# A change to a kernel

A Trainium2 kernel in raw Bass. Each change is traced through the code before it is run; then its result is given, and at the end why.

## The inputs

From the reference program:

~~~python
kernel_name = 'mk_seq_preln_d1_jaxref_r8_5cc6df'
_drawn_inputs = setup_inputs
def setup_inputs(seed: int=0):
    np.random.seed(seed)
    _w = jnp.asarray
    def _L0_attn_setup():
        import jax, jax.numpy as jnp
        import numpy as np
        HEADS = 16
        DIM_HEAD = 64
        ROT_DIM = 32
        SCALE = DIM_HEAD ** (-0.5)
        def _rope(x):
            n = x.shape[2]
            inv_freq = 1.0 / 10000.0 ** (jnp.arange(0, ROT_DIM, 2, dtype=jnp.float32) / ROT_DIM)
            ang = jnp.arange(n, dtype=jnp.float32)[:, None] * inv_freq[None, :]
            cos, sin = (jnp.cos(ang), jnp.sin(ang))
            x_rot, x_pass = (x[..., :ROT_DIM], x[..., ROT_DIM:])
            x1 = x_rot[..., 0::2]
            x2 = x_rot[..., 1::2]
            y1 = x1 * cos - x2 * sin
            y2 = x2 * cos + x1 * sin
            y = jnp.stack([y1, y2], axis=-1).reshape(x_rot.shape)
            return jnp.concatenate([y, x_pass], axis=-1)
        key = jax.random.key(seed)
        ks = jax.random.split(key, 5)
        b, n, d = (4, 256, 128)
        inner = HEADS * DIM_HEAD
        return {'queries': jax.random.normal(ks[0], (b, n, d), jnp.float32), 'Wq': jax.random.normal(ks[1], (d, inner), jnp.float32) * d ** (-0.5), 'Wkv': jax.random.normal(ks[2], (d, 2 * inner), jnp.float32) * d ** (-0.5), 'Wout': jax.random.normal(ks[3], (inner, d), jnp.float32) * inner ** (-0.5), 'bout': jnp.zeros((d,), jnp.float32)}
    _L0_attn_in = _L0_attn_setup()
    def _L0_ffn_setup():
        import jax, jax.numpy as jnp
        import numpy as np
        D_MODEL, D_FF, RANK = (128, 512, 32)
        B, S = (4, 512)
        key = jax.random.key(seed)
        ks = jax.random.split(key, 7)
        return {'x': jax.random.normal(ks[0], (B, S, D_MODEL), dtype=jnp.float32), 'U1': jax.random.normal(ks[1], (D_MODEL, RANK), dtype=jnp.float32) * 0.02, 'V1': jax.random.normal(ks[2], (RANK, D_FF), dtype=jnp.float32) * 0.02, 'b1': jnp.zeros((D_FF,), dtype=jnp.float32), 'U2': jax.random.normal(ks[3], (D_FF, RANK), dtype=jnp.float32) * 0.02, 'V2': jax.random.normal(ks[4], (RANK, D_MODEL), dtype=jnp.float32) * 0.02, 'b2': jnp.zeros((D_MODEL,), dtype=jnp.float32)}
    _L0_ffn_in = _L0_ffn_setup()
    _d = {'L0_attn_queries': _L0_attn_in['queries'], 'L0_attn_Wq': _L0_attn_in['Wq'], 'L0_attn_Wkv': _L0_attn_in['Wkv'], 'L0_attn_Wout': _L0_attn_in['Wout'], 'L0_attn_bout': _L0_attn_in['bout'], 'L0_ffn_U1': _L0_ffn_in['U1'], 'L0_ffn_V1': _L0_ffn_in['V1'], 'L0_ffn_b1': _L0_ffn_in['b1'], 'L0_ffn_U2': _L0_ffn_in['U2'], 'L0_ffn_V2': _L0_ffn_in['V2'], 'L0_ffn_b2': _L0_ffn_in['b2']}
    _x0 = _d['L0_attn_queries']
    _d['L0_attn_queries'] = jax.random.normal(jax.random.fold_in(jax.random.key(seed), 1), (4, 1024, 128), dtype=_x0.dtype)
    del _x0
    return _d
def setup_inputs(seed=0):
    import zlib
    import numpy as np
    out = dict(_drawn_inputs(seed))
    spreads = {'L0_attn_bout': (0.0, 0.1), 'L0_ffn_b1': (0.0, 0.8), 'L0_ffn_b2': (0.0, 0.336)}
    factors = {'L0_ffn_U1': 8.0, 'L0_ffn_V1': 8.0, 'L0_ffn_U2': 8.0, 'L0_ffn_V2': 8.0}
    for name, (base, spread) in spreads.items():
        noise = np.random.default_rng([zlib.crc32(name.encode()), seed]).standard_normal(out[name].shape)
        drawn = base * np.exp(spread * noise) if base else spread * noise
        out[name] = jnp.asarray(drawn.astype(out[name].dtype))
    for name, factor in factors.items():
        out[name] = (out[name] * factor).astype(out[name].dtype)
    return out
~~~

## The kernel

This version passes the check below. Parts that the changes do not touch are left out, as marked.

~~~python
from contextlib import ExitStack
import numpy as np
import concourse.bass as bass
from concourse import mybir
from concourse.alu_op_type import AluOpType as ALU
ACT = mybir.ActivationFunctionType
AX = mybir.AxisListType.X
F32, F16, BF16 = mybir.dt.float32, mybir.dt.float16, mybir.dt.bfloat16
B, N, D = 4, 1024, 128
HEADS, DH, ROT = 16, 64, 32
FF, RANK = 512, 32
P = 128
TILES = B * N // P
KT = N // P
GH = 4
GROUPS = B * HEADS // GH
GPB = HEADS // GH
QW = 256
SLOTS = GH * N // QW
VW = 2 * DH + 1
VP = VW + 1
WSCALE = 16.0
MSCALE = 4096.0
EXP_SCALE = DH ** -0.5 / (WSCALE * WSCALE)
EPS = 1e-5
UNITS = 16
HALF = 8
FOLDS = 4
# ... lines 29 to 39 stand in the diff
    out = []
    for k in range(SLOTS):
# ... lines 42 to 47 stand in the diff
                    out.append((k, s, kind, (chunk, half)))
            if (k, s) in MAX_AT and not (last and k == SLOTS - 1):
                out += [(k, s, "max", (MAX_AT.index((k, s)), half)) for half in range(2)]
    return out
# ... lines 52 to 55 left out
class Iteration:
    def __init__(self, i, first=False, last=False):
        self.i, self.first, self.last = i, first, last
# ... lines 59 to 62 left out
    def at(self, k, s):
# ... lines 64 to 67 left out
def build(nc, x_d, wq_d, wkv_d, wout_d, bout_d, u1_d, v1_d, b1_d, u2_d, v2_d, b2_d, rope_d, ident_d, out_d):
    with ExitStack() as ctx:
        def sb(name, shape, dt):
            return ctx.enter_context(nc.sbuf_tensor(name, shape, dt))
        def pb(name, shape, dt):
            return ctx.enter_context(nc.psum_tensor(name, shape, dt))
        def sem(name):
            return ctx.enter_context(nc.semaphore(name))
        X = sb("X", [P, TILES, D], F32)
        XT = sb("XT", [P, 2, B * N], F16)
        WQK = sb("WQK", [P, 2, 2, 3, HEADS * ROT], F16)
        WV = sb("WV", [P, 2, HEADS * DH], F16)
        WO = sb("WO", [P, HEADS * DH // P, D], F32)
        ROPE = sb("ROPE", [P, 2, N], F32)
        IDENT = sb("IDENT", [P, P], F32)
        IDENT16 = sb("IDENT16", [P, P], F16)
        BO = sb("BO", [P, D], F32)
        B2 = sb("B2", [P, D], F32)
# ... lines 86 to 94 stand in the diff
        KL1 = QK[:, :, 1, :]
        QHL = QK[:, :, 2, :]
        QHM = QK[:, :, 3, :]
        V = sb("V", [P, GH, KT * VP], F16)
        STAGE = sb("STAGE", [P, 4, 2, N], F16)
        KS, QS = STAGE[:, 0:2, :, :], STAGE[:, 2:4, :, :]
        VS = sb("VS", [P, GH, KT * VP], F16)
# ... lines 102 to 105 left out
        PR = sb("PR", [P, 4, 1024], F16)
# ... lines 107 to 110 left out
        OG = sb("OG", [P, 2, KT, P], F32)
        OT = sb("OT", [P, N], F32)
        MS = sb("MS", [P, 2, HALF // 2, N], F16)
        MN = sb("MN", [P, 2, KT], F16)
        ST = sb("ST", [P, TILES, 6], F32)
        MV = sb("MV", [P, TILES, 2], F32)
        VE = sb("VE", [P, TILES], F32)
# ... lines 118 to 129 stand in the diff
        xt_made, xt_hi, xt_lo = sem("xt_made"), sem("xt_hi"), sem("xt_lo")
        w_hi, w_lo, w_swap, set_up, bias_in = sem("w_hi"), sem("w_lo"), sem("w_swap"), sem("set_up"), sem("bias_in")
        tile_made = sem("tile_made")
        rot_read, rot_sum, rot_hi, rot_lo = sem("rot_read"), sem("rot_sum"), sem("rot_hi"), sem("rot_lo")
        pass_hi, pass_lo, v_hi, v_lo = sem("pass_hi"), sem("pass_lo"), sem("v_hi"), sem("v_lo")
        turned, added, max_row = sem("turned"), sem("added"), sem("max_row")
        handed = [sem(f"handed{h}") for h in range(GH)]
        v_handed = [sem(f"v_handed{h}") for h in range(GH)]
# ... lines 138 to 149 stand in the diff
        def freed(kind, args, it):
            if kind == "proj":
                w, c, t = args
                g = it.i + 1
                if t in ("rot", "swap"):
                    return rot_read, g * 8 + ("qk".index(w) * 2 + c) * 2 + (t == "swap") + 1
# ... lines 156 to 161 stand in the diff
            nth = (it.i * 2 - chunk) * 2 + half + 1
            return (turned if kind == "turn" else added), nth
        def before(it, n):
            if n >= 2:
                return it.tiles[n - 2][2:], it
# ... lines 167 to 172 stand in the diff
            if w == "v":
                for r in range(2):
                    rows = bass.ds(b * N + (2 * c + r) * P, P)
                    cols = bass.ds(gi * GH * DH, GH * DH)
                    for n, (xp, wp) in enumerate(((0, 0), (0, 1), (1, 0))):
                        mm = e.matmul(T[bank][:, r * 256:(r + 1) * 256], XT[:, xp, rows], WV[:, wp, cols],
                                      start=(n == 0), stop=(n == 2))
            else:
                rows, cols = bass.ds(b * N + c * 512, 512), bass.ds(gi * GH * ROT, GH * ROT)
                kind = ("rot", "swap", "pass").index(t)
                for n, (xp, wp) in enumerate(((0, 0), (0, 1), (1, 0))):
                    mm = e.matmul(T[bank][:, :], WQK[:, "qk".index(w), wp, kind, cols], XT[:, xp, rows],
                                  start=(n == 0), stop=(n == 2))
            mm.then_inc(tile_made, 1)
        def max_tile(e, head, side, half, bank):
            if half == 0:
                e.wait_ge(max_found, 2 * head + 2)
            for j in range(4):
                mm = e.matmul(T[bank][DH:DH + 1, j * P:(j + 1) * P], MN[:, side, half * 4 + j:half * 4 + j + 1],
                              IDENT16[:, :], start=True, stop=True)
            mm.then_inc(tile_made, 1)
        def turn_tile(e, chunk, half, bank):
            for j in range(4):
                mm = e.transpose(T[bank][:, j * P:(j + 1) * P], OG[:, chunk, half * 4 + j, :], IDENT[:, :])
            mm.then_inc(tile_made, 1)
        def out_tile(e, chunk, half, bank, pair):
            for j in range(4):
                q = half * 4 + j
# ... lines 201 to 206 stand in the diff
                e.wait_ge(*freed(kind0, args0, it0))
                bank = n % 2
                if kind == "proj":
# ... lines 210 to 215 stand in the diff
                    turn_tile(e, chunk, half, bank)
                else:
                    chunk, half = args
                    e.wait_ge(*freed("turn", (chunk, 1), it))
                    out_tile(e, chunk, half, bank, ((it.i - chunk) % GPB) * 2 + chunk)
        def pe_scores(e, it, k, s):
            n, h, quarter = it.slot(k), k // 4, k % 4
            if quarter == 0 and s == 0:
                e.wait_ge(max_row, (it.i * GH + h) * 2 + 2)
            wait(e, exped, 4 * n + s - 1)
            for kk in range(2):
                keys = slice((2 * s + kk) * P, (2 * s + kk + 1) * P)
                rows = slice(quarter * QW, (quarter + 1) * QW)
                e.matmul(S[s % 2][:, kk, :], KHH[:, h, keys], QHL[:, h, rows], start=True, stop=False)
                mm = e.matmul(S[s % 2][:, kk, :], KL1[0:DH + 1, h, keys], QHM[0:DH + 1, h, rows],
                              start=False, stop=True)
            mm.then_inc(scored, 1)
        def pe_values(e, n, k, s, fills):
            qt, half, h, bank = s % 2, s // 2, (k % SLOTS) // 4, k % 2
# ... lines 235 to 290 left out
        def act_rot(e, args, g):
            w, c, _ = args
            st, nth = (QS, KS)["qk".index(w)], "qk".index(w) * 2 + c
            e.wait_ge(rot_sum, g * 4 + nth + 1)
            if nth == 0:
                for h in range(GH):
                    wait(e, handed[h], HAND * g)
            e.activation(st[:, 0, 0, c * 512:(c + 1) * 512], YR[:, :], ACT.Copy).then_inc(rot_hi, 1)
        def act_max(e, head, place, half, made, bank):
# ... lines 300 to 305 stand in the diff
                if kind == "proj":
                    act_tile(e, kind, args, made, it.i + 1, bank)
                elif kind == "max":
# ... lines 309 to 314 stand in the diff
            for n, kind, args in it.back(k, s, 3):
                if kind == "proj" and args[2] == "swap":
                    act_rot(e, args, it.i + 1)
        def act_copy_out(e, n, k):
            e.wait_ge(pv_done, 2 * n + 2)
            wait(e, normed, n - 1)
            e.activation(OS[:, k % 2, :, :], O[k % 2][:, :, 0:VW], ACT.Copy).then_inc(o_copied, 1)
        def act_unit(e, u, half, place_u):
# ... lines 323 to 326 left out
            e.activation(MS[:, (place_u // HALF) % 2, q, c * 512:(c + 1) * 512], M[place_u % 2][:, :], ACT.Copy,
                         scale=-1.0 / MSCALE).then_inc(unit_copied, 1)
# ... lines 329 to 343 left out
        def dve_tile(e, kind, args, made, g, bank):
# ... lines 345 to 357 left out
            else:
                e.wait_ge(v_hi, g * 4 + c + 1)
                vs = VS[:, :, :].rearrange("p h (t v) -> p h t v", v=VP)
                for r in range(2):
                    src = T[bank][:, r * 256:(r + 1) * 256].rearrange("p (h d) -> p h d", d=DH)
                    tt = e.tensor_tensor(vs[:, :, 2 * c + r, DH:2 * DH], src, vs[:, :, 2 * c + r, 0:DH], ALU.subtract)
                tt.then_inc(v_lo, 1)
        def dve_tiles(e, it, k, s):
            for n, kind, args in it.back(k, s, 1):
# ... lines 367 to 378 stand in the diff
                e.wait_ge(unit_copied, (half + 1) * HALF)
            for level in ((0,), (1, 2), (3,))[part]:
                w = N // 2 >> level
                if level:
                    e.wait_ge(folded, half * FOLDS + level)
                e.tensor_tensor(ms[:, :, 0:w], ms[:, :, 0:w], ms[:, :, w:2 * w], ALU.min).then_inc(folded, 1)
            if part == 2:
# ... lines 386 to 388 left out
        def dve_rest(e, n, k, pair):
            buf = (2 * k + pair) % 4
            e.wait_ge(exped, 4 * n + 2 * pair + 2)
            e.tensor_tensor(PR[:, buf, :], PF[:, buf, :], PF[:, buf, :].bitcast(BF16)[:, 1:2048:2],
                            ALU.subtract).then_inc(rest_made, 1)
        def dve_slot(e, it, k):
# ... lines 395 to 400 stand in the diff
                    dve_rest(e, n, k, 0)
                for part in range(3):
                    place_u = 4 * k + s + LEAD - 2 - part
                    if place_u % HALF == HALF - 1 and not (it.last and place_u >= GH * UNITS):
                        place = place_u // HALF
                        dve_fold(e, it.i * (GH * UNITS // HALF) + place, place, part)
        def pool_sum(e, args, g):
            w, c, _ = args
            nth = g * 4 + "qk".index(w) * 2 + c
# ... lines 410 to 412 left out
        def pool_rot(e, args, g):
            w, c, _ = args
            st, nth = (QS, KS)["qk".index(w)], "qk".index(w) * 2 + c
            cols = slice(c * 512, (c + 1) * 512)
            e.wait_ge(rot_hi, g * 4 + nth + 1)
            e.tensor_tensor(st[:, 1, 0, cols], YR[:, :], st[:, 0, 0, cols], ALU.subtract).then_inc(rot_lo, 1)
        def pool_norm(e, n, k):
            h, side, q = (k % SLOTS) // 4, k % 2, (k % 4) * 2
            e.wait_ge(o_copied, n + 1)
            wait(e, normed, n)
            e.tensor_tensor(ON[:, :, :], OS[:, side, :, 0:DH], OS[:, side, :, DH:2 * DH], ALU.add).then_inc(o_sum, 1)
            e.tensor_tensor(RS[:, :, :], OS[:, side, :, 2 * DH:VW], MINUS_ONE[:, :, :], ALU.pow).then_inc(o_sum, 1)
# ... lines 425 to 430 stand in the diff
                    if kind == "proj" and args[2] == "swap":
                        pool_sum(e, args, it.i + 1)
                for n, kind, args in it.back(k, s, 4):
                    if kind == "proj" and args[2] == "swap":
                        pool_rot(e, args, it.i + 1)
                if s == 2 and (not it.first or k >= 2):
                    if k - 2 == 0 and not it.first:
                        e.wait_ge(*freed("turn", (0, 1), Iteration(it.i - 1)))
# ... lines 439 to 444 stand in the diff
                sp.dma_start(V[:, h, :], VS[:, h, :]).then_inc(v_handed[h], 16)
                return
            for t in range(2):
                top, low = slice(32 * t, 32 * t + 32), slice(DH + 32 * t, DH + 32 * t + 32)
                sp.dma_start(QK[top, h, 0:2, :], STAGE[rows, 0:2, t, :]).then_inc(handed[h], 16)
                sp.dma_start(QK[top, h, 2:4, :], STAGE[rows, 2:3, t, :].broadcast_to([32, 2, N])).then_inc(handed[h], 16)
                sp.dma_start(QK[low, h, 0:3:2, :], STAGE[rows, 0:4:3, t, :]).then_inc(handed[h], 16)
        def sp_iteration(sp, it):
            for what, h in HAND_ORDER:
# ... lines 454 to 462 left out
                else:
                    sp.wait_ge(scored, (it.i - (h == GH - 1)) * 64 + 16 * h + 16)
                hand_over(sp, what, h)
        block = ctx.enter_context(nc.Block())
        def loop(e, body):
            body(e, Iteration(0, first=True))
            with e.Fori(1, GROUPS - 1) as i:
                body(e, Iteration(i))
# ... lines 471 to 477 stand in the diff
        def _(sp):
            xr = x_d.rearrange("b (t p) d -> p (b t) d", p=P)
            sp.dma_start(X[:, 0:KT, :], xr[:, 0:KT, :]).then_inc(x_in[0], 16)
            sp.dma_start(IDENT[:, :], ident_d).then_inc(rope_in, 16)
            sp.dma_start(WRAW[:, 1:3, :], wkv_d.rearrange("p (a n) -> p a n", a=2)).then_inc(w_in, 16)
            sp.dma_start(ROPE[:, :, :], rope_d.rearrange("p (a n) -> p a n", a=2)).then_inc(rope_in, 16)
            for b in range(1, B):
                sp.dma_start(X[:, b * KT:(b + 1) * KT, :], xr[:, b * KT:(b + 1) * KT, :]).then_inc(x_in[b], 16)
# ... lines 486 to 492 left out
            for h in range(GH):
                hand_over(sp, "v", h)
            loop(sp, sp_iteration)
            for c in range(FC):
                sp.wait_ge(f_out, c + 1)
                sp.dma_start(out_d.rearrange("b (t p) d -> p (b t) d", p=P)[:, 4 * c:4 * c + 4, :],
                             X[:, 4 * c:4 * c + 4, :]).then_inc(stored, 16)
# ... lines 500 to 512 stand in the diff
            pool.memset(VS[:, :, :].rearrange("p h (t v) -> p h t v", v=VP)[:, :, :, 2 * DH:VP], WSCALE).then_inc(set_up, 1)
            pool.wait_ge(rope_in, 32)
            pool.tensor_copy(IDENT16[:, :], IDENT[:, :]).then_inc(set_up, 1)
            for w in range(2):
                pool.wait_ge(w_lo, 2 * w + 1)
                pair = WQK[:, w, :, 0, :].rearrange("p a (n e) -> p a n e", e=2)
                swap = WQK[:, w, :, 1, :].rearrange("p a (n e) -> p a n e", e=2)
                pool.tensor_scalar(swap[:, :, :, 0], pair[:, :, :, 1], -1.0, None, ALU.mult).then_inc(w_swap, 1)
                pool.tensor_copy(swap[:, :, :, 1], pair[:, :, :, 0]).then_inc(w_swap, 1)
            for args in PROJ:
                if args[2] == "pass":
# ... lines 524 to 531 stand in the diff
                    xs = X[:, b * KT + t, :]
                    tt = pool.tensor_tensor(xs, xs, BO[:, :], ALU.add)
                tt.then_inc(bias_in, 1)
            def body(e, it):
                for k in range(SLOTS):
                    pool_slot(e, it, k)
# ... lines 538 to 544 stand in the diff
            act.dma_start(BO[:, :], bout_d.rearrange("(a n) -> a n", a=1).broadcast_to([P, D])).then_inc(small_in, 16)
# ... lines 546 to 554 stand in the diff
                    for kind, d0 in ((0, 0), (2, ROT)):
                        act.activation(WQK[:, w, 0, kind, :].rearrange("p (h d) -> p h d", d=ROT),
                                       src[:, :, d0:d0 + ROT], ACT.Copy, scale=WSCALE).then_inc(w_hi, 1)
                else:
                    act.activation(WV[:, 0, :], WRAW[:, 2, :], ACT.Copy, scale=WSCALE).then_inc(w_hi, 1)
            def xt_part(c):
                act.wait_ge(xt_made, c + 1)
                act.activation(XT[:, 0, c * 512:(c + 1) * 512], S[c % 2][:, :, :].rearrange("p a b -> p (a b)"),
                               ACT.Copy).then_inc(xt_hi, 1)
# ... lines 564 to 583 left out
                    act_slot(e, it, k)
            loop(act, body)
            act_copy_out(act, END - 2, SLOTS - 2)
            act_copy_out(act, END - 1, SLOTS - 1)
# ... lines 588 to 603 stand in the diff
                pe.wait_ge(xn_made, c // 2 + 1)
                if c == 0:
                    pe.wait_ge(rope_in, 32)
                wait(pe, xt_lo, c - 1)
                for j in range(4):
                    mm = pe.transpose(S[c % 2][:, :, :].rearrange("p a b -> p (a b)")[:, j * P:(j + 1) * P],
                                      XN[:, c * 4 + j, :], IDENT[:, :])
                mm.then_inc(xt_made, 1)
            turn_x(0)
            turn_x(1)
            pe.wait_ge(xt_lo, 2)
            pe.wait_ge(w_swap, 4)
            pe.wait_ge(w_lo, 5)
            pre = Iteration(-1)
            for n, args in enumerate(PROJ):
                if n >= 2:
                    pe.wait_ge(*freed("proj", PROJ[n - 2], pre))
# ... lines 621 to 627 stand in the diff
            for u in range(LEAD):
                if u % UNITS == 0:
                    pe.wait_ge(handed[u // UNITS], HAND)
                wait(pe, unit_copied, u - 1)
                unit = u % UNITS
                pe.matmul(M[u % 2][:, :], QHL[:, u // UNITS, (unit // 2) * P:(unit // 2 + 1) * P],
                          KHH[:, u // UNITS, (unit % 2) * 512:(unit % 2 + 1) * 512],
# ... lines 635 to 639 left out
            pe.wait_ge(xt_lo, 8)
            def body(e, it):
                for k in range(SLOTS):
                    if k == 4 and it.first:
                        e.wait_ge(wo_in, 16)
                    pe_slot(e, it, k)
# ... lines 646 to 651 stand in the diff
                kind, args = lastit.tiles[half - 2][2:]
                pe.wait_ge(*freed(kind, args, lastit))
                turn_tile(pe, 1, half, half)
# ... lines 655 to 699 stand in the diff
                for t in range(t0, t1):
                    bs = dve.bn_stats(ST[:, t, :], X[:, t, :])
                bs.then_inc(s1, 1)
                dve.wait_ge(s1, base + 1)
                for t in range(t0, t1):
                    ba = dve.bn_aggr(MV[:, t, :], ST[:, t, :])
                ba.then_inc(s2, 1)
                dve.wait_ge(s2, base + 1)
                dve.tensor_scalar(VE[:, t0:t1], MV[:, t0:t1, 1], EPS, None, ALU.add).then_inc(var_eps, 1)
            def ln_apply(t0, t1, s):
                for t in range(t0, t1):
                    ts = dve.tensor_scalar(XN[:, t, :], X[:, t, :], MV[:, t, 0:1], RSTD[:, t:t + 1],
                                           ALU.subtract, ALU.mult)
                ts.then_inc(s, 1)
# ... lines 714 to 747 left out
            for half in range(2):
                for part in range(3):
                    dve_fold(dve, half, half, part)
            def body(e, it):
# ... lines 752 to 757 stand in the diff
            for half in range(2):
# ... lines 759 to 788 stand in the diff
    both = [np.tile(np.repeat(f(ang).T, 2, axis=0), (GH, 1)) for f in (np.cos, np.sin)]
    return np.ascontiguousarray(np.concatenate(both, axis=1).astype(np.float32))
ROPE_TABLE = rope_table()
IDENTITY = np.eye(P, dtype=np.float32)
_INS = ["L0_attn_queries", "L0_attn_Wq", "L0_attn_Wkv", "L0_attn_Wout", "L0_attn_bout", "L0_ffn_U1", "L0_ffn_V1",
        "L0_ffn_b1", "L0_ffn_U2", "L0_ffn_V2", "L0_ffn_b2"]
def kernel(**inputs):
# ... lines 796 to 800 left out
    args = [nc.dram_tensor(n, a.shape, mybir.dt.from_np(a.dtype), kind="ExternalInput").ap() for n, a in arrays.items()]
    args.append(nc.dram_tensor("out", (B, N, D), F32, kind="ExternalOutput").ap())
# ... lines 803 to 805 left out
~~~

## The check

Each version is built for the chip and then run in the instruction-level simulator with its race detector on. The run must end, and the outputs must be finite and agree with the reference within bounds. A version can fail by a data race, a semaphore race, a deadlock, NaN or inf, wrong values, a read of memory that it has not written, or a refusal by the build. The simulator fills memory that was never written with NaN and refuses most reads of bytes that still belong to an earlier tile.

## Change 1, to the kernel above

~~~diff
--- before.py
+++ after.py
@@ -29,11 +29,16 @@
 HAND = 6 * 16
 PV_LAG = 5
 LEAD = 24
+CHUNK = 4
+FC = TILES // CHUNK
+EARLY = (B - 1) * KT // CHUNK
 PROJ_AT = [(3, 3), (4, 0), (4, 1), (4, 3), (5, 0), (5, 1), (5, 3), (6, 0), (6, 1), (6, 3), (7, 0), (7, 3),
            (8, 0), (8, 1), (8, 3), (9, 0)]
 PROJ = [(w, c, t) for w in "qk" for c in range(2) for t in ("rot", "swap", "pass")] + [("v", c, "v") for c in range(4)]
 OUT_AT = {(4, 2): ("turn", 1, 0), (5, 2): ("turn", 1, 1), (6, 2): ("out", 1, 0), (8, 2): ("out", 1, 1),
           (12, 0): ("turn", 0, 0), (12, 2): ("turn", 0, 1), (13, 0): ("out", 0, 0), (13, 2): ("out", 0, 1)}
+TURN_X_AT = [(c + 2, 1) for c in range(EARLY)]
+DOWN_AT = [(c + 3, 0) for c in range(EARLY)]
 MAX_AT = [(3, 2), (7, 2), (11, 2), (15, 2)]
 HAND_ORDER = [("qk", 3), ("v", 3), ("qk", 0), ("qk", 1), ("v", 0), ("v", 1), ("qk", 2), ("v", 2)]
 def tiles_of(first, last):
@@ -42,6 +47,10 @@
         for s in range(4):
             if (k, s) in PROJ_AT and not last:
                 out.append((k, s, "proj", PROJ[PROJ_AT.index((k, s))]))
+            if last and (k, s) in TURN_X_AT:
+                out.append((k, s, "turn_x", TURN_X_AT.index((k, s))))
+            if last and (k, s) in DOWN_AT:
+                out.append((k, s, "down", DOWN_AT.index((k, s))))
             if (k, s) in OUT_AT:
                 kind, chunk, half = OUT_AT[k, s]
                 if not (first and chunk == 1):
@@ -86,9 +95,12 @@
         B1 = sb("B1", [P, FF // P], F32)
         B1R = sb("B1R", [FF // P, P], F32)
         U1 = sb("U1", [P, RANK], F32)
-        V1 = sb("V1", [RANK, FF], F32)
+        V1 = sb("V1", [3 * RANK, FF], F32)
         U2 = sb("U2", [P, FF // P, RANK], F32)
-        V2 = sb("V2", [RANK, D], F32)
+        V2 = sb("V2", [2 * RANK, D], F32)
+        U1P = sb("U1P", [P, 2, 3, RANK], F16)
+        V1P = sb("V1P", [3 * RANK, FF], F16)
+        U2P = sb("U2P", [P, FF // P, 2, RANK], F16)
         WRAW = sb("WRAW", [P, 3, HEADS * DH], F32)
         QK = sb("QK", [P, GH, 4, N], F16)
         KHH = QK[:, :, 0, :]
@@ -118,12 +130,16 @@
         MINUS_HALF = sb("MINUS_HALF", [P, TILES], F32)
         RSTD = sb("RSTD", [P, TILES], F32)
         XN = PF[:, :, :].rearrange("p a (t d) -> p (a t) d", d=D)
-        XT2, PT2, QT2, _ = (QK[:, h, :, :].rearrange("p a b -> p (a b)").bitcast(F32) for h in range(GH))
-        HG, HG2 = (STAGE[:, a:a + 2, :, :].rearrange("p a b c -> p (a b c)").bitcast(F32) for a in (0, 2))
+        XN2 = WRAW[:, :, :].rearrange("p a (t d) -> p (a t) d", d=D)
+        DOWN = STAGE[:, 0:2, :, :].rearrange("p a b c -> p (a b c)")
+        H = [QK[:, h, :, :].rearrange("p a b -> p (a b)").bitcast(F32) for h in range(2)]
+        HR = [QK[:, 2, 2 * a:2 * a + 2, :].rearrange("p a b -> p (a b)") for a in range(2)]
+        QT = QK[:, 3, :, :].rearrange("p a b -> p (a b)").bitcast(F32)
         S = [pb(f"S{n}", [P, 2, QW], F32) for n in range(2)]
         M = [pb(f"M{n}", [P, 512], F32) for n in range(2)]
         O = [pb(f"O{n}", [P, 2, 256], F32) for n in range(2)]
         T = [pb(f"TILE{n}", [P, 512], F32) for n in range(2)]
+        HB = [s[:, :, :].rearrange("p a b -> p (a b)") for s in S] + [m[:, :] for m in M]
         x_in = [sem(f"x_in{b}") for b in range(B)]
         w_in, wo_in, small_in, rope_in = sem("w_in"), sem("wo_in"), sem("small_in"), sem("rope_in")
         stats, aggr, var_eps, rstd, xn_made = (sem(n) for n in ("stats", "aggr", "var_eps", "rstd", "xn_made"))
@@ -138,12 +154,14 @@
         unit_made, unit_copied, folded, max_found = (sem(n) for n in ("unit_made", "unit_copied", "folded", "max_found"))
         scored, exped, rest_made = sem("scored"), sem("exped"), sem("rest_made")
         pv_done, o_copied, o_sum, normed = sem("pv_done"), sem("o_copied"), sem("o_sum"), sem("normed")
-        f_stats, f_aggr, f_xn = sem("f_stats"), sem("f_aggr"), sem("f_xn")
-        f_turn, f_xt, f_p, f_pc, f_h, f_g, f_q, f_qc, f_y, f_out = (
-            sem(f"f_{n}") for n in ("turn", "xt", "p", "pc", "h", "g", "q", "qc", "y", "out"))
-        f_bias, stored = sem("f_bias"), sem("stored")
+        f_w_hi, f_w_lo, f_stats, f_aggr, f_xn = (sem(f"f_{n}") for n in ("w_hi", "w_lo", "stats", "aggr", "xn"))
+        f_xt_hi, f_xt_lo, f_down_hi, f_down_lo = (sem(f"f_{n}") for n in ("xt_hi", "xt_lo", "down_hi", "down_lo"))
+        f_h, f_gelu, f_rest, f_q, f_qt, f_y, f_out, f_bias = (
+            sem(f"f_{n}") for n in ("h", "gelu", "rest", "q", "qt", "y", "out", "bias"))
+        stored = sem("stored")
         powers_set = sem("powers_set")
         b1_turned, b1_copied = sem("b1_turned"), sem("b1_copied")
+        SMALL = 10 * 16
         def wait(e, s, value):
             if not (isinstance(value, int) and value <= 0):
                 e.wait_ge(s, value)
@@ -156,6 +174,10 @@
                 if t == "pass":
                     return pass_lo, g * 4 + "qk".index(w) * 2 + c + 1
                 return v_lo, g * 4 + c + 1
+            if kind == "turn_x":
+                return f_xt_lo, args + 1
+            if kind == "down":
+                return f_down_lo, args + 1
             if kind == "max":
                 return max_row, (it.i * GH + 1 + args[0]) * 2 + args[1] + 1
             chunk, half = args
@@ -167,6 +189,8 @@
             if it.first:
                 return [("proj", PROJ[-2 + n]), ("max", (-1, n))][1], it
             return Iteration(it.i - 1).tiles[n - 2][2:], Iteration(it.i - 1)
+        def normalised(t):
+            return XN2[:, t, :] if t < EARLY * CHUNK else XN[:, t - EARLY * CHUNK, :]
         def proj_tile(e, args, g, bank):
             w, c, t = args
             gi, b = g % GPB, g // GPB
@@ -201,6 +225,20 @@
                 mm = e.matmul(T[bank][:, j * P:(j + 1) * P], OT[:, q * P:(q + 1) * P], WO[:, pair, :],
                               start=True, stop=True)
             mm.then_inc(tile_made, 1)
+        def turn_x_tile(e, c, bank):
+            e.wait_ge(f_xn, c + 1)
+            for j in range(CHUNK):
+                mm = e.transpose(T[bank][:, j * P:(j + 1) * P], normalised(CHUNK * c + j), IDENT[:, :])
+            mm.then_inc(tile_made, 1)
+        def down_tile(e, c, bank):
+            if c == 0:
+                e.wait_ge(f_w_lo, 5)
+            e.wait_ge(f_xt_lo, c + 1)
+            rows = slice(c * 512, (c + 1) * 512)
+            for n, (wp, xp) in enumerate(((0, 0), (1, 0), (0, 1))):
+                mm = e.matmul(T[bank][0:3 * RANK, :], U1P[:, wp, :, :].rearrange("p a r -> p (a r)"),
+                              XT[:, xp, rows], start=(n == 0), stop=(n == 2))
+            mm.then_inc(tile_made, 1)
         def pe_tiles(e, it, k, s):
             for n, kind, args in it.at(k, s):
                 (kind0, args0), it0 = before(it, n)
@@ -210,6 +248,10 @@
                     proj_tile(e, args, it.i + 1, bank)
                 elif kind == "max":
                     max_tile(e, it.i * GH + 1 + args[0], (1 + args[0]) % 2, args[1], bank)
+                elif kind == "turn_x":
+                    turn_x_tile(e, args, bank)
+                elif kind == "down":
+                    down_tile(e, args, bank)
                 elif kind == "turn":
                     chunk, half = args
                     e.wait_ge(normed, it.slot(8 if chunk == 0 else 0))
@@ -300,6 +342,16 @@
             e.wait_ge(tile_made, made)
             e.activation(QHM[DH:DH + 1, place, half * 512:(half + 1) * 512], T[bank][DH:DH + 1, :],
                          ACT.Copy).then_inc(max_row, 1)
+        def act_turn_x(e, c, made, bank):
+            e.wait_ge(tile_made, made)
+            e.activation(XT[:, 0, c * 512:(c + 1) * 512], T[bank][:, :], ACT.Copy).then_inc(f_xt_hi, 1)
+        def act_down(e, c, made, bank):
+            e.wait_ge(tile_made, made)
+            if c == 0:
+                for h in range(GH):
+                    e.wait_ge(handed[h], HAND * GROUPS)
+            e.activation(DOWN[0:3 * RANK, c * 512:(c + 1) * 512], T[bank][0:3 * RANK, :],
+                         ACT.Copy).then_inc(f_down_hi, 1)
         def act_tiles(e, it, k, s):
             for n, kind, args in it.at(k, s):
                 made, bank = it.tile0 + n + 1, n % 2
@@ -309,6 +361,10 @@
                     if args[1] == 0:
                         wait(e, scored, (it.i * GH + 1 + args[0]) * 16 - 48)
                     act_max(e, None, (1 + args[0]) % GH, args[1], made, bank)
+                elif kind == "turn_x":
+                    act_turn_x(e, args, made, bank)
+                elif kind == "down":
+                    act_down(e, args, made, bank)
                 elif kind == "turn":
                     e.wait_ge(tile_made, made)
                     e.activation(OT[:, args[1] * 512:(args[1] + 1) * 512], T[bank][:, :], ACT.Copy).then_inc(turned, 1)
@@ -367,12 +423,64 @@
                 made, bank = it.tile0 + n + 1, n % 2
                 if kind == "proj":
                     dve_tile(e, kind, args, made, it.i + 1, bank)
+                elif kind == "turn_x":
+                    dve_turn_x(e, args, bank)
+                elif kind == "down":
+                    dve_down(e, args, bank)
                 elif kind == "out":
                     chunk, half = args
                     b = (it.i - chunk) // GPB
                     e.wait_ge(tile_made, made)
                     xs = X[:, bass.ds(b * KT + half * 4, 4), :]
                     e.tensor_tensor(xs, T[bank][:, :].rearrange("p (t d) -> p t d", d=D), xs, ALU.add).then_inc(added, 1)
+        def dve_turn_x(e, c, bank):
+            cols = slice(c * 512, (c + 1) * 512)
+            e.wait_ge(f_xt_hi, c + 1)
+            e.tensor_tensor(XT[:, 1, cols], T[bank][:, :], XT[:, 0, cols], ALU.subtract).then_inc(f_xt_lo, 1)
+        def dve_down(e, c, bank):
+            mid = DOWN[RANK:2 * RANK, c * 512:(c + 1) * 512]
+            e.wait_ge(f_down_hi, c + 1)
+            e.tensor_tensor(mid, T[bank][RANK:2 * RANK, :], mid, ALU.subtract).then_inc(f_down_lo, 1)
+        def ff_stats(e, c):
+            for t in range(CHUNK * c, CHUNK * c + CHUNK):
+                bs = e.bn_stats(ST[:, t, :], X[:, t, :])
+            bs.then_inc(f_stats, 1)
+        def ff_aggr(e, c):
+            e.wait_ge(f_stats, c + 1)
+            for t in range(CHUNK * c, CHUNK * c + CHUNK):
+                ba = e.bn_aggr(MV[:, t, :], ST[:, t, :])
+            ba.then_inc(f_aggr, 1)
+            e.wait_ge(f_aggr, c + 1)
+            e.tensor_scalar(VE[:, CHUNK * c:CHUNK * c + CHUNK], MV[:, CHUNK * c:CHUNK * c + CHUNK, 1], EPS, None,
+                            ALU.add).then_inc(var_eps, 1)
+        def ff_apply(e, c):
+            e.wait_ge(rstd, B + c + 1)
+            for t in range(CHUNK * c, CHUNK * c + CHUNK):
+                ts = e.tensor_scalar(normalised(t), X[:, t, :], MV[:, t, 0:1], RSTD[:, t:t + 1],
+                                     ALU.subtract, ALU.mult)
+            ts.then_inc(f_xn, 1)
+        def dve_ff(e, k, s):
+            if s == 1 and k < EARLY:
+                ff_stats(e, k)
+            if s == 3 and k < EARLY:
+                ff_aggr(e, k)
+            if s == 3 and 1 <= k <= EARLY:
+                ff_apply(e, k - 1)
+        def split_ff_weights(e):
+            e.wait_ge(small_in, SMALL)
+            for r in range(3):
+                e.tensor_scalar(U1P[:, 0, r, :], U1[:, :], WSCALE, None, ALU.mult).then_inc(f_w_hi, 1)
+            e.tensor_scalar(V1P[:, :], V1[:, :], WSCALE, None, ALU.mult).then_inc(f_w_hi, 1)
+            e.tensor_scalar(U2P[:, :, 0, :], U2[:, :, :], WSCALE, None, ALU.mult).then_inc(f_w_hi, 1)
+            e.wait_ge(f_w_hi, 5)
+            for r in range(3):
+                e.scalar_tensor_tensor(U1P[:, 1, r, :], U1[:, :], WSCALE, U1P[:, 0, r, :], ALU.mult,
+                                       ALU.subtract).then_inc(f_w_lo, 1)
+            low = V1P[2 * RANK:3 * RANK, :]
+            e.scalar_tensor_tensor(low, V1[2 * RANK:3 * RANK, :], WSCALE, low, ALU.mult,
+                                   ALU.subtract).then_inc(f_w_lo, 1)
+            e.scalar_tensor_tensor(U2P[:, :, 1, :], U2[:, :, :], WSCALE, U2P[:, :, 0, :], ALU.mult,
+                                   ALU.subtract).then_inc(f_w_lo, 1)
         def dve_fold(e, half, place, part):
             ms = MS[:, place % 2, :, :]
             if part == 0:
@@ -395,6 +503,8 @@
             n = it.slot(k)
             for s in range(4):
                 dve_tiles(e, it, k, s)
+                if it.last:
+                    dve_ff(e, k, s)
                 if s == 0 and (not it.first or k > 0):
                     dve_rest(e, it.slot(k - 1), k - 1, 1)
                 if s == 2:
@@ -425,6 +535,13 @@
             e.wait_ge(o_sum, 2 * n + 2)
             e.tensor_tensor(OG[:, h // 2, q:q + 2, (h % 2) * DH:(h % 2 + 1) * DH], ON[:, :, :],
                             RS[:, :, :].broadcast_to([P, 2, DH]), ALU.mult).then_inc(normed, 1)
+        def take_rstd(pool, nth, t0, t1):
+            pool.wait_ge(var_eps, nth + 1)
+            pool.tensor_tensor(RSTD[:, t0:t1], VE[:, t0:t1], MINUS_HALF[:, t0:t1], ALU.pow).then_inc(rstd, 1)
+        def pool_ff_bias(e, c):
+            e.wait_ge(f_xn, c + 1)
+            xs = X[:, CHUNK * c:CHUNK * c + CHUNK, :]
+            e.tensor_tensor(xs, xs, B2[:, None, :].broadcast_to([P, CHUNK, D]), ALU.add).then_inc(f_bias, 1)
         def pool_slot(e, it, k):
             for s in range(4):
                 for n, kind, args in it.back(k, s, 1):
@@ -439,6 +556,10 @@
                     if k - 2 == 8 and not it.first:
                         e.wait_ge(*freed("turn", (1, 1), it))
                     pool_norm(e, it.slot(k - 2), k - 2)
+                if it.last and s == 0 and 1 <= k <= EARLY:
+                    take_rstd(e, B + k - 1, CHUNK * (k - 1), CHUNK * k)
+                if it.last and s == 0 and 2 <= k <= EARLY + 1:
+                    pool_ff_bias(e, k - 2)
         def hand_over(sp, what, h):
             rows = slice(32 * h, 32 * h + 32)
             if what == "v":
@@ -471,7 +592,6 @@
             body(e, Iteration(GROUPS - 1, last=True))
         END = GROUPS * SLOTS
         end = Iteration(GROUPS)
-        FC = B * N // 512
         tail0 = PRE_TILES + FIRST_TILES + (GROUPS - 2) * MID_TILES + len(tiles_of(False, True))
         assert tail0 % 2 == 0
         @block.sync
@@ -500,13 +620,10 @@
             sp.wait_ge(stored, 16 * FC)
         @block.gpsimd
         def _(pool):
-            def take_rstd(nth, t0, t1):
-                pool.wait_ge(var_eps, nth + 1)
-                pool.tensor_tensor(RSTD[:, t0:t1], VE[:, t0:t1], MINUS_HALF[:, t0:t1], ALU.pow).then_inc(rstd, 1)
             pool.memset(MINUS_HALF[:, :], -0.5).then_inc(powers_set, 1)
             pool.memset(MINUS_ONE[:, :, :], -1.0).then_inc(powers_set, 1)
             pool.wait_ge(powers_set, 2)
-            take_rstd(0, 0, KT)
+            take_rstd(pool, 0, 0, KT)
             pool.wait_ge(rstd, 1)
             pool.memset(QK[DH:DH + 32, :, 1, :], MSCALE).then_inc(set_up, 1)
             pool.wait_ge(set_up, 1)
@@ -524,8 +641,8 @@
                     pool_sum(pool, args, 0)
                     pool_rot(pool, args, 0)
             for b in range(1, B):
-                take_rstd(b, b * KT, (b + 1) * KT)
-            pool.wait_ge(small_in, 16 * 7)
+                take_rstd(pool, b, b * KT, (b + 1) * KT)
+            pool.wait_ge(small_in, SMALL)
             for b in range(B):
                 pool.wait_ge(xn_made, b + 1)
                 for t in range(KT):
@@ -538,7 +655,10 @@
             loop(pool, body)
             pool_norm(pool, END - 2, SLOTS - 2)
             pool_norm(pool, END - 1, SLOTS - 1)
-            take_rstd(B, 0, TILES)
+            for c in range(EARLY, FC):
+                take_rstd(pool, B + c, CHUNK * c, CHUNK * c + CHUNK)
+            for c in range(EARLY, FC):
+                pool_ff_bias(pool, c)
         @block.scalar
         def _(act):
             act.dma_start(WRAW[:, 0, :], wq_d).then_inc(w_in, 16)
@@ -546,9 +666,11 @@
             act.dma_start(B2[:, :], b2_d.rearrange("(a n) -> a n", a=1).broadcast_to([P, D])).then_inc(small_in, 16)
             act.dma_start(B1R[:, :], b1_d.rearrange("(c p) -> c p", p=P)).then_inc(small_in, 16)
             act.dma_start(U1[:, :], u1_d).then_inc(small_in, 16)
-            act.dma_start(V1[:, :], v1_d).then_inc(small_in, 16)
+            for r in range(3):
+                act.dma_start(V1[r * RANK:(r + 1) * RANK, :], v1_d).then_inc(small_in, 16)
             act.dma_start(U2[:, :, :], u2_d.rearrange("(c p) r -> p c r", p=P)).then_inc(small_in, 16)
-            act.dma_start(V2[:, :], v2_d).then_inc(small_in, 16)
+            for r in range(2):
+                act.dma_start(V2[r * RANK:(r + 1) * RANK, :], v2_d).then_inc(small_in, 16)
             def w_part(w):
                 if w < 2:
                     src = WRAW[:, w, :].rearrange("p (h d) -> p h d", d=DH)
@@ -588,16 +710,28 @@
             for half in range(2):
                 act.wait_ge(tile_made, tail0 + half + 1)
                 act.activation(OT[:, half * 512:(half + 1) * 512], T[half][:, :], ACT.Copy).then_inc(turned, 1)
+            def gelu(c):
+                wait(act, f_q, c - 1)
+                for f in range(FF // P):
+                    act.wait_ge(f_h, 4 * c + f + 1)
+                    act.activation(H[c % 2][:, f * 512:(f + 1) * 512], HB[f], ACT.Gelu_apprx_tanh,
+                                   bias=B1[:, f:f + 1], scale=1.0 / (WSCALE * WSCALE)).then_inc(f_gelu, 1)
+            def q_copy(c):
+                act.wait_ge(f_q, c + 1)
+                wait(act, f_y, c - 3)
+                act.activation(QT[0:2 * RANK, (c % 4) * 512:(c % 4 + 1) * 512],
+                               O[c % 2][0:2 * RANK, :, :].rearrange("p a b -> p (a b)"), ACT.Copy,
+                               scale=1.0 / WSCALE).then_inc(f_qt, 1)
+            gelu(0)
             for c in range(FC):
-                act.wait_ge(f_turn, c + 1)
-                act.activation(XT2[:, (c % 4) * 512:(c % 4 + 1) * 512], M[0][:, :], ACT.Copy).then_inc(f_xt, 1)
-                for f in range(4):
-                    act.wait_ge(f_h, 4 * c + f + 1)
-                    if f == 0:
-                        wait(act, f_q, c - 1)
-                    act.activation((HG, HG2)[c % 2][:, f * 512:(f + 1) * 512],
-                                   S[f % 2][:, :, :].rearrange("p a b -> p (a b)"), ACT.Gelu_apprx_tanh,
-                                   bias=B1[:, f:f + 1]).then_inc(f_g, 1)
+                if c + 1 < FC:
+                    gelu(c + 1)
+                q_copy(c)
+                for late in range(EARLY, FC):
+                    if c == 2:
+                        act_turn_x(act, late, tail0 + 4 + late - EARLY + 1, late % 2)
+                    if c == 3:
+                        act_down(act, late, tail0 + 6 + late - EARLY + 1, late % 2)
         @block.tensor
         def _(pe):
             def turn_x(c):
@@ -621,7 +755,7 @@
                 proj_tile(pe, args, 0, n % 2)
             for c in range(2, 8):
                 turn_x(c)
-            pe.wait_ge(small_in, 16 * 7)
+            pe.wait_ge(small_in, SMALL)
             pe.transpose(M[0][:, 0:FF // P], B1R[:, :], IDENT[0:FF // P, 0:FF // P]).then_inc(b1_turned, 1)
             pe.wait_ge(b1_copied, 1)
             pe.wait_ge(set_up, 3)
@@ -646,6 +780,42 @@
             loop(pe, body)
             for back in range(4 * SLOTS - PV_LAG, 4 * SLOTS):
                 pe_values(pe, END - SLOTS + back // 4, back // 4, back % 4, GROUPS - 1)
+            def up(c):
+                pe.wait_ge(f_down_lo, c + 1)
+                for f in range(FF // P):
+                    wait(pe, f_gelu, 4 * (c - 1) + f + 1)
+                    pe.matmul(HB[f], V1P[:, f * P:(f + 1) * P], DOWN[0:3 * RANK, c * 512:(c + 1) * 512],
+                              start=True, stop=True).then_inc(f_h, 1)
+            def down2(c):
+                wait(pe, f_qt, c - 1)
+                for part in range(2):
+                    for f in range(FF // P):
+                        if part == 0:
+                            pe.wait_ge(f_gelu, 4 * c + f + 1)
+                            h = H[c % 2][:, :].bitcast(BF16)[:, f * 1024 + 1:(f + 1) * 1024:2]
+                        else:
+                            pe.wait_ge(f_rest, 2 * c + f // 2 + 1)
+                            h = HR[c % 2][:, f * 512:(f + 1) * 512]
+                        mm = pe.matmul(O[c % 2][0:2 * RANK, :, :].rearrange("p a b -> p (a b)"),
+                                       U2P[:, f, :, :].rearrange("p a r -> p (a r)"), h,
+                                       start=(part == 0 and f == 0), stop=(part == 1 and f == FF // P - 1))
+                mm.then_inc(f_q, 1)
+            def up2(c):
+                pe.wait_ge(f_qt, c + 1)
+                if c < 2:
+                    pe.wait_ge(added, GROUPS * 4)
+                elif c < 4:
+                    pe.wait_ge(f_down_lo, EARLY + c - 2 + 1)
+                else:
+                    pe.wait_ge(f_out, c - 1)
+                for j in range(CHUNK):
+                    at = (c % 4) * 512 + j * P
+                    mm = pe.matmul(T[c % 2][:, j * P:(j + 1) * P], QT[0:2 * RANK, at:at + P], V2[:, :],
+                                   start=True, stop=True)
+                mm.then_inc(f_y, 1)
+            pe.wait_ge(unit_copied, 64 * UNITS)
+            pe.wait_ge(exped, 4 * END)
+            up(0)
             pe.wait_ge(normed, END)
             lastit = Iteration(GROUPS - 1, last=True)
             for half in range(2):
@@ -655,45 +825,19 @@
             pe.wait_ge(turned, GROUPS * 4)
             for half in range(2):
                 out_tile(pe, 1, half, half, HEADS // 2 - 1)
-            pe.wait_ge(unit_copied, 64 * UNITS)
-            pe.wait_ge(exped, 4 * END)
-            def part_a(c):
-                pe.wait_ge(f_xn, c + 1)
-                wait(pe, f_xt, c)
-                for j in range(4):
-                    mm = pe.transpose(M[0][:, j * P:(j + 1) * P], XN[:, (4 * c + j) % 32, :], IDENT[:, :])
-                mm.then_inc(f_turn, 1)
-                pe.wait_ge(f_xt, c + 1)
-                wait(pe, f_pc, c)
-                pe.matmul(M[1][0:RANK, :], U1[:, :], XT2[:, (c % 4) * 512:(c % 4 + 1) * 512],
-                          start=True, stop=True).then_inc(f_p, 1)
-            def part_b(c):
-                pe.wait_ge(f_pc, c + 1)
-                for f in range(4):
-                    wait(pe, f_g, 4 * c + f - 1)
-                    pe.matmul(S[f % 2][:, :, :].rearrange("p a b -> p (a b)"), V1[:, f * P:(f + 1) * P],
-                              PT2[0:RANK, (c % 4) * 512:(c % 4 + 1) * 512], start=True, stop=True).then_inc(f_h, 1)
-            def part_c(c):
-                wait(pe, f_qc, c)
-                for f in range(4):
-                    pe.wait_ge(f_g, 4 * c + f + 1)
-                    mm = pe.matmul(O[0][0:RANK, :, :].rearrange("p a b -> p (a b)"), U2[:, f, :],
-                                   (HG, HG2)[c % 2][:, f * 512:(f + 1) * 512], start=(f == 0), stop=(f == 3))
-                mm.then_inc(f_q, 1)
-                pe.wait_ge(f_qc, c + 1)
-                wait(pe, f_out, c - 1) if c >= 2 else pe.wait_ge(added, GROUPS * 4)
-                for j in range(4):
-                    mm = pe.matmul(T[c % 2][:, j * P:(j + 1) * P],
-                                   QT2[0:RANK, (c % 4) * 512 + j * P:(c % 4) * 512 + (j + 1) * P], V2[:, :],
-                                   start=True, stop=True)
-                mm.then_inc(f_y, 1)
-            pe.wait_ge(o_copied, END)
-            part_a(0)
             for c in range(FC):
-                part_b(c)
                 if c + 1 < FC:
-                    part_a(c + 1)
-                part_c(c)
+                    up(c + 1)
+                down2(c)
+                if c >= 1:
+                    up2(c - 1)
+                for late in range(EARLY, FC):
+                    if c == 2:
+                        wait(pe, f_out, late - EARLY + 1)
+                        turn_x_tile(pe, late, late % 2)
+                    if c == 3:
+                        down_tile(pe, late, late % 2)
+            up2(FC - 1)
         @block.vector
         def _(dve):
             def ln_stats(t0, t1, s1, s2, base):
@@ -752,6 +896,7 @@
                 for k in range(SLOTS):
                     if it.first and k == 12:
                         e.wait_ge(bias_in, B)
+                        split_ff_weights(e)
                     dve_slot(e, it, k)
             loop(dve, body)
             dve_rest(dve, END - 1, SLOTS - 1, 1)
@@ -759,30 +904,39 @@
                 dve.wait_ge(tile_made, tail0 + 2 + half + 1)
                 xs = X[:, (B - 1) * KT + half * 4:(B - 1) * KT + half * 4 + 4, :]
                 dve.tensor_tensor(xs, T[half][:, :].rearrange("p (t d) -> p t d", d=D), xs, ALU.add).then_inc(added, 1)
+            def rest(c):
+                wait(dve, f_q, c - 1)
+                for half in range(2):
+                    cols = slice(half * 1024, half * 1024 + 1024)
+                    dve.wait_ge(f_gelu, 4 * c + 2 * half + 2)
+                    dve.tensor_tensor(HR[c % 2][:, cols], H[c % 2][:, cols],
+                                      H[c % 2][:, :].bitcast(BF16)[:, half * 2048 + 1:half * 2048 + 2048:2],
+                                      ALU.subtract).then_inc(f_rest, 1)
+            def result(c):
+                dve.wait_ge(f_bias, c + 1)
+                dve.wait_ge(f_y, c + 1)
+                xs = X[:, CHUNK * c:CHUNK * c + CHUNK, :]
+                dve.tensor_tensor(xs, T[c % 2][:, :].rearrange("p (t d) -> p t d", d=D), xs, ALU.add).then_inc(f_out, 1)
+            rest(0)
             dve.wait_ge(added, GROUPS * 4)
+            for c in range(EARLY, FC):
+                ff_stats(dve, c)
+            for c in range(EARLY, FC):
+                ff_aggr(dve, c)
+            rest(1)
             dve.wait_ge(pv_done, 2 * END)
-            ln_stats(0, TILES, f_stats, f_aggr, 0)
-            dve.wait_ge(rstd, B + 1)
-            for c in range(FC):
-                ln_apply(4 * c, 4 * c + 4, f_xn)
-            dve.wait_ge(f_xn, FC)
-            for t in range(TILES):
-                tt = dve.tensor_tensor(X[:, t, :], X[:, t, :], B2[:, :], ALU.add)
-            tt.then_inc(f_bias, 1)
-            dve.wait_ge(f_bias, 1)
-            def copy_p(c):
-                dve.wait_ge(f_p, c + 1)
-                dve.tensor_copy(PT2[0:RANK, (c % 4) * 512:(c % 4 + 1) * 512], M[1][0:RANK, :]).then_inc(f_pc, 1)
-            copy_p(0)
-            for c in range(FC):
-                if c + 1 < FC:
-                    copy_p(c + 1)
-                dve.wait_ge(f_q, c + 1)
-                dve.tensor_copy(QT2[0:RANK, (c % 4) * 512:(c % 4 + 1) * 512],
-                                O[0][0:RANK, :, :].rearrange("p a b -> p (a b)")).then_inc(f_qc, 1)
-                dve.wait_ge(f_y, c + 1)
-                xs = X[:, 4 * c:4 * c + 4, :]
-                dve.tensor_tensor(xs, T[c % 2][:, :].rearrange("p (t d) -> p t d", d=D), xs, ALU.add).then_inc(f_out, 1)
+            for c in range(EARLY, FC):
+                ff_apply(dve, c)
+            for c in range(2, FC):
+                rest(c)
+                result(c - 2)
+                for late in range(EARLY, FC):
+                    if c == 3:
+                        dve_turn_x(dve, late, late % 2)
+                    if c == 4:
+                        dve_down(dve, late, late % 2)
+            result(FC - 2)
+            result(FC - 1)
 def rope_table():
     inv = np.float32(1.0) / np.float32(10000.0) ** (np.arange(0, ROT, 2, dtype=np.float32) / np.float32(ROT))
     ang = np.arange(N, dtype=np.float32)[:, None] * inv[None, :]
~~~

### Trace

1. The diff, in order.
- Constants: `CHUNK`=4, `FC`=32//4=8, `EARLY`=3*8//4=6; `TURN_X_AT` is (2..7, 1) and `DOWN_AT` is (3..8, 0); `tiles_of` adds both in the last iteration.
- SBUF: `V1` grows to 96 rows and `V2` to 64; new `U1P`, `V1P`, `U2P`; views `XN2` on `WRAW`, `DOWN` on `STAGE`, `H`/`HR`/`QT` on `QK`. PSUM: `HB` names the S and M banks.
- Semaphores: a new set of `f_*`; `SMALL`=160. `freed` gains two kinds.
- PE, ACT and DVE tile helpers for turn_x and down; DVE `ff_stats`, `ff_aggr`, `ff_apply`, `split_ff_weights`; Pool `take_rstd` and `pool_ff_bias` per chunk.
- Tails of Pool, ACT, PE and DVE rewritten, with chunks 6 and 7 ("late") turned and projected inside the tail.

2. Does `SMALL` match its DMAs? BO, B2, B1R, U1, three V1, U2, two V2 make 10 DMAs of 16, so 160. PE, Pool and `split_ff_weights` all wait for that full total, so the Trainium skill's DMA page (only the full count means the data landed) is respected.

3. Is the split arithmetic right? `U1P` repeats the columns three times, so `T[bank][0:96]` holds 16p in each third. `DOWN` rows 0:32 are hi, 32:64 become `T - hi`, and 64:96 are hi. `V1P` rows are hi, hi, lo. The product is hi·hi + lo·hi + hi·lo at scale 256, and the Gelu scale is 1/256. `q` keeps U2 hi in rows 0:32 and lo in 32:64, scaled by 1/16 and summed by the doubled `V2`. `f_w_hi` reaches 3+1+1=5 and `f_w_lo` 5. The values fit.

4. Are the views large enough, and free? `XN2` has 3*8=24 tiles, for t<24. `DOWN` has 2*2*1024=4096 columns, which is 8*512. `H[c]` is 4096 fp16 = 2048 fp32. For `STAGE`, ACT waits `handed[h]` at 96*16 on all heads before `act_down(0)`. For `QK`, ACT's first Gelu waits `f_h`, which PE issues after every score matmul; the skill's TensorE page says matmuls complete in program order. These accesses are closed. The full SBUF total cannot be formed from the printed lines; growth is about 1.9 KiB.

5. The early chunks in the last iteration. DVE does stats at (k,1) and aggr at (k,3), Pool takes rstd at (k+1,0), and DVE applies at (k+1,3). For chunk 0: `var_eps` 5, then `rstd` 5, then `f_xn` 1. PE turns at (2,1), needing `f_xn` 1, available after DVE (1,3). Chunk 5: stats at (5,1), rstd at (6,0), apply at (6,3) giving `f_xn` 6, turn at (7,1). Pool bias for chunk k-2 comes at (k,0), after its apply. No cycle appears.

6. Tile banks in the last iteration: tx0 n=0, down0 n=1, tx1 n=2, max n=3 and 4, down1 n=5, tx2 n=6, turn n=7, down2 n=8, and so on, 26 in total. Could a bank wait block? n=4 at (3,2) waits `f_xt_lo` 2, made by DVE at (3,2) from ACT's copy at (3,1), both ahead of it. n=17 at (7,2) waits `f_xt_lo` 6, made the same way. n=20 waits `f_down_lo` 6 from down5 at (8,1). Twelve tiles were added, so the parity of `tail0` stays even. `f_down_lo` stands at 6 when the loop ends, since only chunks 0..5 run there.

7. Entry to the tail. PE waits `unit_copied` 1024 and `exped` 4*END, runs `up(0)`, then `normed`, the turns and the outs. ACT copies O and the turned tiles before `gelu(0)`, and none of these waits on Gelu. DVE runs `rest(0)` after both final additions, whose tiles PE issues without needing `rest`. Then chunks 6 and 7 get stats, aggr and apply, with Pool supplying `rstd` 11 and 12 and then the bias. Nothing blocks here.

8. PE's loop, by trips. c=0: `up(1)`, `down2(0)`. c=1: `up(2)`, `down2(1)`, `up2(0)`, gated by `added` 64. c=2: `up(3)`, `down2(2)`, `up2(1)`; then `turn_x_tile(6)` waits `f_out` 1 and `turn_x_tile(7)` waits `f_out` 2. DVE supplies these: at c=2 `rest(2)`, `result(0)`; at c=3 `rest(3)`, `result(1)`. `rest(3)` needs `f_gelu` 16, which needs `up(3)`, already issued on PE before the turn tiles. ACT reaches `gelu(3)` in its c=2 trip before its own `act_turn_x`, so both turn tiles can run.

9. c=3 on PE. The order is `up(4)`, `down2(3)`, `up2(2)`, and only then the `late` loop with `down_tile(6)`. `up2(2)` takes the branch `elif c < 4: pe.wait_ge(f_down_lo, EARLY + c - 2 + 1)`, so it waits for 6+0+1 = 7. Who raises it to 7? `f_down_lo` is incremented only in `dve_down`; step 6 left it at 6. The seventh increment is `dve_down(6)`, which waits `f_down_hi` 7, from `act_down(6)`, which waits `tile_made` at `tail0 + 6 + 0 + 1`. That count needs `down_tile(6)`, which stands behind `up2(2)` on the same PE stream. PE waits for an instruction it has not yet issued.

10. Could another engine raise it anyway? DVE at c=4 runs `rest(4)`, `result(2)`, then `dve_down`. `result(2)` waits `f_y` 3, which is `up2(2)` itself. So DVE too holds `dve_down(6)` behind the blocked instruction. ACT at c=3 runs `q_copy(3)` and then stops in `act_down(6)`. The cycle closes in two ways and on every schedule. Tile counts offer no escape: before `down_tile(6)`, `tile_made` is at most tail0+6 (2 turns, 2 outs, 2 turn_x).

11. Weighing: the arithmetic, views and early tiles hold, with no race seen ahead of this point. The certain fault is PE's wait for `f_down_lo` 7 in `up2(2)` ahead of `down_tile(6)`. The forecast is that the run stops there without finishing.

Verdict before the run: it deadlocks (chance of passing: 3 in 100).

### Result

The version deadlocked.

~~~text
DeadlockException: Deadlock detected!
simulate(): machine quiescent with 38 timeline(s) still parked — deadlock:
  core 0 I-218: parked on SemWait { wait: SyncWait { sync_type: semaphore, id: 167, ant_name: Some("f_out"), wait_mode: sem_ge_imm, wait_value: Some(3), wait_reg: None }, receive_overhead_ns: 0 }
  core 0 I-2725: parked on SemWait { wait: SyncWait { sync_type: semaphore, id: 121, ant_name: Some("tile_made"), wait_mode: sem_ge_imm, wait_value: Some(527), wait_reg: None }, receive_overhead_ns: 8 }
  core 0 I-7292: parked on SemWait { wait: SyncWait { sync_type: semaphore, id: 160, ant_name: Some("f_down_lo"), wait_mode: sem_ge_imm, wait_value: Some(7), wait_reg: None }, receive_overhead_ns: 29 }
[cut]
~~~

## Trying a fix

Steps 9 and 10 found it: `f_down_lo` 7 is PE's gate in `up2(2)`, `tile_made` 527 is ACT's in `act_down(6)`, and `f_out` 3 is SP's. Late downs must precede `up2(2)` on PE and `result(2)` on DVE; moving one side alone leaves a cycle. The message is cut.

~~~diff
--- before.py
+++ after.py
@@ -830,12 +830,13 @@
                     up(c + 1)
                 down2(c)
+                if c == 3:
+                    for late in range(EARLY, FC):
+                        down_tile(pe, late, late % 2)
                 if c >= 1:
                     up2(c - 1)
-                for late in range(EARLY, FC):
-                    if c == 2:
+                if c == 2:
+                    for late in range(EARLY, FC):
                         wait(pe, f_out, late - EARLY + 1)
                         turn_x_tile(pe, late, late % 2)
-                    if c == 3:
-                        down_tile(pe, late, late % 2)
             up2(FC - 1)
         @block.vector
@@ -930,10 +931,11 @@
             for c in range(2, FC):
                 rest(c)
+                if c == 4:
+                    for late in range(EARLY, FC):
+                        dve_down(dve, late, late % 2)
                 result(c - 2)
-                for late in range(EARLY, FC):
-                    if c == 3:
+                if c == 3:
+                    for late in range(EARLY, FC):
                         dve_turn_x(dve, late, late % 2)
-                    if c == 4:
-                        dve_down(dve, late, late % 2)
             result(FC - 2)
             result(FC - 1)
~~~

PE issues both late down tiles after `down2(3)`; ACT copies them after `q_copy(3)`, and DVE raises `f_down_lo` to 8 after `rest(4)`, before `result(2)`. None of those steps needs `up2(2)`, so both cycles open. Each T bank is still released before reuse, and no count or space changes. The remaining risk is a race or a wrong value in tail work that the deadlock hid; the printed waits seem to cover it. Chance of passing: 87 in 100.

The patched version passed the check.

The run confirms that with both moves the tail finishes and its outputs agree. The patch cures the fault; neither move was run alone, nor the patched version on a chip. It gives up the placing of `up2(2)` and `result(2)` ahead of the late down tiles. "Late downs must precede" was too strict. While the `f_down_lo` gates stay, only chunk 6's down must precede `up2(2)` and `result(2)`, because the count of 7 needs no more than `dve_down(6)`. Chunk 7's down must precede `up2(3)`, which waits for 8, and `result(3)`. A gate on `f_xt_lo` and later down tiles would be another design.

## Why change 1 failed

The rule comes from the code: each engine runs its stream in order, and a `wait_ge` blocks what follows, so no wait may depend on an instruction behind it in its own stream, directly or through other engines.

Before the change `part_a` and `part_b` used the M and S banks, and in this loop T served only the result tiles.

A chip would hang too: the cycle lies in the kernel's own semaphores, and the Trainium skill's page on debugging hangs names unsatisfiable waits as a cause. Not run.

The trace in hindsight. The forecast was right. Step 9 decided it, and step 10 showed that neither ACT nor DVE could supply the seventh increment; with `tail0` at 520, its ceiling of tail0+6 is 526, one below the awaited count. Step 6 places the DVE tile work by `it.back`, whose definition is left out; step 5 rests on the printed `dve_ff` and `pool_slot` conditions, and the printed `assert tail0 % 2 == 0` holds the parity of `tail0`. The first result settles that the run got as far as `up2(2)`: the early tiles, `turn_x_tile` 6 and 7, and the first two results did not block. The full space sum, which step 4 left open, was no obstacle to the build. The pass of the patched version bears out the arithmetic of step 3 within the check's bounds.

To carry over. When work or a wait is placed in an engine's stream, as with the late chunks in this pipelined tail, follow each affected wait to the instructions that its count needs, and on through the waits that stand ahead of those instructions on other engines. They may stand on any engine, but none that the chain needs may stand behind the wait in the waiting engine's own stream.
